# A change to a kernel

A Trainium2 kernel in raw Bass. Each change is traced through the code before it is run; then its result is given, and at the end why.

## The inputs

The reference program's inputs, by name, type and shape:

~~~text
L0_attn_hidden_states: float32 [4, 256, 512]
L0_attn_Wqkv: float32 [512, 544]
L0_attn_Wo: float32 [512, 512]
L0_ffn_qweight_gu: uint32 [64, 2752]
L0_ffn_qzeros_gu: uint32 [4, 344]
L0_ffn_scales_gu: float32 [4, 2752]
L0_ffn_g_idx_gu: int32 [512]
L0_ffn_qweight_down: uint32 [172, 512]
L0_ffn_qzeros_down: uint32 [10, 64]
L0_ffn_scales_down: float32 [10, 512]
L0_ffn_g_idx_down: int32 [1376]
~~~

## The kernel

This version passes the check below. Parts that the changes do not touch are left out, as marked.

~~~python
from contextlib import ExitStack
import numpy as np
import concourse.bass as bass
from concourse import mybir
F32 = mybir.dt.float32
F32R = mybir.dt.float32r
I32 = mybir.dt.int32
U8 = mybir.dt.uint8
BF16 = mybir.dt.bfloat16
ALU = mybir.AluOpType
ACT = mybir.ActivationFunctionType
AX_X = mybir.AxisListType.X
P = 128
# ... lines 14 to 19 left out
class Steps:
# ... lines 21 to 25 left out
    def wait(self):
        self.eng.wait_ge(self.sem, self.base + self.n)
def macaron_block(nc, x_in, w_qkv, w_o, qw_gu, qz_gu, sc_gu, gi_gu, qw_d, qz_d, sc_d, gi_d, out):
    B, S, D = x_in.shape
    T = B * S
    HD = (w_qkv.shape[1] - D) // 2
    NH = D // HD
    F = qw_d.shape[0] * 8
    G_GU, G_D = sc_gu.shape[0], sc_d.shape[0]
    TT = T // P
    KT = D // P
    NJ = (F + P - 1) // P
# ... lines 38 to 41 left out
    NO = NH // 8
    NU = 3 * NO
# ... lines 44 to 58 left out
    q_rows = nc.dram_tensor("q_rows", (B, 2, P, KT * S), F32, kind="Internal").ap()
# ... lines 60 to 62 left out
    def place(name, shape, dt, size):
        t = nc.alloc_sbuf_tensor_at(name, shape, dt, offset=at[0])
        n = int(np.prod(shape[1:])) * size
        at[0] += (n + 63) // 64 * 64
        return t
    x = place("x", [P, TT, D], F32, 4)
    w_near = place("w_near", [P, 2, KT, 2, SECW[0]], F32R, 4)
    w_d = place("w_d", [P, NJ, 2, D], F32R, 4)
    xt_at = at[0]
    xt = place("xt", [P, 2, KT, HALF], F32R, 4)
    xn = place("xn", [P, 2, D], F32, 4)
    ident = place("ident", [P, P], F32, 4)
    swap = place("swap", [P, P], F32, 4)
    ident_b = place("ident_b", [P, P], BF16, 2)
    causal = place("causal", [P, P], BF16, 2)
    pid = place("pid", [P, 4], I32, 4)
    pmask = place("pmask", [P, 8], F32, 4)
    kmask = place("kmask", [P, 2], F32, 4)
    slope = place("slope", [P, 2, NS], F32, 4)
    slope_in = place("slope_in", [P, NS], F32, 4)
    shifts = place("shifts", [P, 2], I32, 4)
    low4 = place("low4", [P, 4], U8, 1)
    graw = place("graw", [P, 2 * KT], I32, 4)
    gidx = place("gidx", [P, KT + NJ], I32, 4)
    gneg = place("gneg", [P, KT + NJ], I32, 4)
    stats = place("stats", [P, 4, 6], F32, 4)
    mv = place("mv", [P, TT, 2], F32, 4)
# ... lines 90 to 96 stand in the diff
    wf = place("wf", [P, 2, D], F32, 4)
    zs = [place(f"zs{n}", [P, KT, 2, w], U8, 1) for n, w in enumerate(SECW)]
    at[0] = max(at[0], dq_at + 4 * (KT * (D + 9 * HD) + KT * D + KT * S))
    ff_at = at[0] = (at[0] + 255) // 256 * 256
    sil = place("sil", [P, 2, HALF], F32, 4)
    hf = place("hf", [P, 2, HALF], F32, 4)
    hs = place("hs", [P, 2, 2, HALF], F32R, 4)
    tail_at = at[0]
    w_mid = place("w_mid", [P, 2, KT, 2, SECW[1]], F32R, 4)
    w_far = place("w_far", [P, 2, KT, 2, SECW[2]], F32R, 4)
    w_sec = (w_near, w_mid, w_far)
    top = at[0]
    at[0] = ff_at
    zw = place("zw", [64, WPR], I32, 4)
    zi = place("zi", [64, F], I32, 4)
    z8 = place("z8", [64, F], U8, 1)
    assert at[0] <= tail_at
    at[0] = dq_at
    wqkv = place("wqkv", [P, KT, D + 9 * HD], F32, 4)
    wo = place("wo", [P, KT, D], F32, 4)
    xa = place("xa", [P, KT, S], F32, 4)
    assert at[0] <= ff_at
    at[0] = ff_at
    pt_b = place("pt_b", [P, 4, 2, S], F32, 4)
    at_t = place("at_t", [P, 2, KT, S], F32, 4)
    assert at[0] <= tail_at
# ... lines 123 to 144 left out
    with ctx:
        bank = [ctx.enter_context(nc.psum_tensor(f"bank{n}", [P, 512], F32)) for n in range(6)]
# ... lines 147 to 180 left out
        nmr_ok = sem("shift_ready")
# ... lines 182 to 217 left out
        a_mt = sem("max_transposed")
        a_mhi = sem("max_hi_ready")
        a_mlo = sem("max_lo_ready")
        m_in = [sem(f"max_rows_placed{b}") for b in range(B)]
        a_st = sem("shifted_scores_t_done")
        a_exp = sem("exp_done")
        a_sel = sem("exp_masked")
        a_near = sem("first_keys_times_v")
        a_pv = sem("all_keys_times_v")
        a_even = sem("even_heads_taken")
        a_odd = sem("odd_heads_added")
        a_sw = sem("sums_swapped")
        a_norm = sem("attn_normed")
        a_y = sem("attn_projected")
        a_x = sem("attn_x_updated")
        stored = sem("out_stored")
        block = ctx.enter_context(nc.Block())
        def tile_no(kind, s, t):
            return {"ffn": 4 * s + t + (8 if s >= 2 else 0), "attn": 8 + 2 * s + t}[kind]
        def jt(s, p):
            return ROWS1[p] if s == 1 else p
        def score_units(b, n):
            if b == 0:
                return [(1, 4 + n)] if 1 <= n < 8 else []
            if b == 1 and n < 9:
# ... lines 243 to 250 stand in the diff
            return bank[5] if s < 2 else bank[1 if (s, p) == (2, 1) else 7]
        def acc(s, t):
            return bank[t] if s < 2 else bank[(4, 2, 3, 5)[t]]
        def fill_steps(n):
            count = (0, 0, 2, 0, 2, 2, 0, 2, 2, 0, 2, 2, 2)
            return range(sum(count[:n]), sum(count[:n + 1]))
        def ln_bank(b, t):
            return bank[6 + t] if b == 0 else (bank[7 - t] if b == 1 else bank[t])
        def kv_bank(b):
            return bank[6 + b] if b < 2 else bank[0]
        def q_bank(b, h):
            return bank[6 + h] if b == 0 else (bank[7 - h] if b == 1 else bank[1 - h])
        def out_bank(b, t):
            return (bank[1 - t], bank[t], bank[4 + t], bank[t])[b]
        def normed(b):
            return xa if b == B - 1 else at_t[:, (b + 1) % 2, :, :]
        def section(j):
            n = 0 if j < SEC[1] else (1 if j < SEC[2] else 2)
            return n, slice((j - SEC[n]) * P, (j - SEC[n]) * P + jw(j))
        def w_gu(part, kt, gu, j):
            n, cols = section(j)
            return w_sec[n][:, part, kt, gu, cols]
        def gu_weights(part, j):
            n, cols = section(j)
            return w_sec[n][:, part, :, :, cols]
# ... lines 276 to 282 left out
        def _(sp):
            def load_raw(j):
                if j >= 3:
                    sp.wait_ge(gu_w, j - 2)
                for e in range(2):
                    src = bass.AP(qw_gu.tensor, j * P, [[2 * F, D // 8], [F, 2], [1, jw(j)]])
                    dst = raw[64 * e:64 * e + 64, j % 3, 0:2 * jw(j)].rearrange("p (g n) -> p g n", g=2)
                    sp.dma_start(dst, src).then_inc(raw_in[j % 3], 16)
            def load_raw_d(j):
                if j >= 2:
                    sp.wait_ge(d_w, j - 1)
                src = bass.AP(qw_d.tensor, j * (P // 8) * D, [[D, jw(j) // 8], [0, 8], [1, D]])
                sp.dma_start(raw_d[0:jw(j), j % 2, :], src).then_inc(raw_d_in[j % 2], 16)
# ... lines 296 to 344 left out
            def constant_rows(b):
                dst = qp[b][:, :, :].bitcast(F32).rearrange("p h q -> p (h q)")
                for s in range(2):
                    sp.dma_start(dst[64 * s + 16:64 * s + 32, :], slope_rows[s]).then_inc(q_in[b], 16)
# ... lines 349 to 355 left out
            def q_to_rows(b, h):
                sp.wait_ge(q_out[b], 64 if b == 1 else 32 * (h + 1))
                dst = qp[b][:, :, :].bitcast(F32).rearrange("p (o m) q -> p o (m q)", o=NO)
                for s in range(2):
                    for row0, part in ((0, 0), (32, 1), (48, 0)):
                        src = bass.AP(q_rows.tensor, ((2 * b + part) * P + HD * s) * KT * S + 2 * h * S,
                                      [[KT * S, HD], [2 * HD * KT * S, NO], [1, 2 * S]])
                        rows = dst[64 * s + row0:64 * s + row0 + HD, :, 2 * h * S:2 * (h + 1) * S]
                        sp.dma_start(rows, src).then_inc(q_in[b], 16)
# ... lines 365 to 386 left out
            sp.wait_ge(a_st, 2 * NU)
# ... lines 388 to 392 left out
            sp.wait_ge(a_st, 2 * NU * B)
# ... lines 394 to 407 left out
        def _(pool):
# ... lines 409 to 416 left out
            st.wait()
# ... lines 418 to 421 left out
            def groups(cols, count):
                g, neg = gidx[:, cols], gneg[:, cols]
                st.did(nc.gpsimd.tensor_scalar(neg, g, 0.0, float(count), ALU.is_lt, ALU.mult))
                st.wait()
                st.did(nc.gpsimd.tensor_tensor(g, neg, g, ALU.add))
                st.wait()
# ... lines 428 to 436 left out
            def gather_down(j):
                row = bass.IndirectOffsetOnAxis(ap=gidx[0:jw(j), KT + j:KT + j + 1], axis=0)
                dst = w_d[0:jw(j), j, :, :].rearrange("p a n -> p (a n)")[:, 0:D + D // 4].bitcast(F32)
                nc.gpsimd.indirect_dma_start(dst, None, d_rows, row).then_inc(d_gathered[j], 16)
            pool.wait_ge(gi_sel, 2)
            groups(slice(0, KT), G_GU)
            st.wait()
# ... lines 444 to 451 left out
            st.wait()
# ... lines 453 to 482 left out
            st.wait()
            st.did(nc.gpsimd.affine_select(out=kconst[:, :], in_=kconst[:, :], compare_op=ALU.is_ge, fill=0.0,
                                           base=3 * STEP, pattern=[[1, S]], channel_multiplier=-STEP))
            st.wait()
# ... lines 487 to 492 left out
            st.wait()
            far = vp[:, :, :, :, :].rearrange("p b t u d -> p (b t u d)")[:, 0:S]
            st.did(nc.gpsimd.tensor_scalar(far, kconst[:, :], kmask[:, 0:1], kmask[:, 1:2], ALU.is_ge, ALU.mult))
            st.did(nc.gpsimd.tensor_scalar(kconst[:, :], kconst[:, :], pmask[:, 2:3], pmask[:, 3:4], ALU.mult,
                                           ALU.add))
            st.wait()
# ... lines 499 to 501 left out
            for b in range(B):
                for n in range(NU):
                    o, u = divmod(n, 3)
                    pool.wait_ge(a_exp, 2 * (NU * b + n) + 2)
# ... lines 506 to 511 left out
                                            channel_multiplier=-1).then_inc(a_sel, 1)
        @block.scalar
        def _(act):
            gu3 = sc_gu.rearrange("r (g n) -> r g n", g=2)
            def scale_rows(n, cols, src):
                act.dma_start(s_rows[n].rearrange("r (g n) -> r g n", g=2)[:, :, cols], gu3[:, :, src])\
                    .then_inc(s_ok[n], 16)
            act.dma_start(zw[0:2 * G_GU, :], qz_gu.rearrange("r (g w) -> (r g) w", g=2)).then_inc(z_in, 16)
            for e in range(2):
                act.dma_start(graw[64 * e:64 * e + 64, :], gi_gu.rearrange("(r k) -> r k", k=2 * KT))\
                    .then_inc(gi_in, 16)
            scale_rows(0, slice(0, SECW[0]), slice(0, SECW[0]))
            act.dma_start(zw[32:32 + G_D, 0:D // 8], qz_d).then_inc(zd_in, 16)
            whole = F // P
            act.dma_start(gidx[:, KT:KT + whole], gi_d[0:whole * P].rearrange("(j p) -> p j", p=P),
                          allow_slow_non_contiguous=True)\
                .then_inc(gi_d_in, 16)
            act.wait_ge(gi_zeroed, 1)
            act.dma_start(gidx[0:F - whole * P, KT + whole:KT + NJ],
                          gi_d[whole * P:F].rearrange("(j p) -> p j", j=1),
                          allow_slow_non_contiguous=True).then_inc(gi_d_in, 16)
            scale_rows(1, slice(0, SECW[1]), slice(SEC[1] * P, SEC[2] * P))
            scale_rows(2, slice(0, SECW[2]), slice(SEC[2] * P, F))
            act.dma_start(d_rows[:, 0:D], sc_d).then_inc(d_rows_ok, 16)
            def xt_high(s, t):
                act.wait_ge(tr_ok, tile_no("ffn", s, t) + 1)
# ... lines 538 to 549 stand in the diff
                nc.scalar.copy(gu_weights(0, j), gu_product(j)).then_inc(gu_hi, 1)
            def d_high(j):
                act.wait_ge(d_w, j + 1)
                nc.scalar.copy(d_weights(0, j), wf[0:jw(j), j % 2, :]).then_inc(d_hi, 1)
            def silu(s, p):
                n = NJ * s + p
                act.wait_ge(gate_ok, n + 1)
                if n >= 2:
                    act.wait_ge(h_ok, n - 1)
                if n == 0:
                    for done in z_ok:
                        act.wait_ge(done, 16)
                    act.wait_ge(d_rows_ok, 32)
                nc.scalar.activation(sil[0:jw(jt(s, p)), n % 2, :], gate_bank(s, p)[0:jw(jt(s, p)), :], ACT.Silu)\
                    .then_inc(sil_ok, 1)
            def h_high(s, p):
                n = NJ * s + p
                act.wait_ge(h_ok, n + 1)
                if n >= 2:
                    act.wait_ge(down_ok, n - 1)
                if (s, p) == (2, 1):
                    act.wait_ge(a_y, 2 * (B - 1))
                nc.scalar.copy(hs[0:jw(jt(s, p)), n % 2, 0, :], hf[0:jw(jt(s, p)), n % 2, :]).then_inc(h_hi, 1)
            def x_copy(b, t):
                act.wait_ge(tr_ok, tile_no("attn", b, t) + 1)
                nc.scalar.copy(xa[:, :, t * P:(t + 1) * P],
# ... lines 576 to 582 left out
            def q_high(b, h):
# ... lines 584 to 586 left out
                src = q_bank(b, h)[:, :].rearrange("p (m q) -> p m q", m=2)
                nc.scalar.activation(qst[:, 0, 2 * h:2 * h + 2, :], src, ACT.Copy, scale=HD ** -0.5)\
# ... lines 589 to 600 left out
            def exps(b, n):
                o, u = divmod(n, 3)
                g, e = NO * b + o, NU * b + n
# ... lines 604 to 607 left out
                for s in range(2):
                    act.wait_ge(a_st, 2 * e + s + 1)
                    dst = pt[o % 2][:, 2 * u:2 * u + 2, s, :] if u < 2 else pt_far[:, :, s, :]
                    src = bank[4 + s][:, :].rearrange("p (h q) -> p h q", h=2 if u < 2 else 4)
                    nc.scalar.activation(dst, src, ACT.Exp).then_inc(a_exp, 1)
            def even_heads(g):
# ... lines 614 to 617 left out
                for dst, m in ((num, 4), (den, 5)):
                    nc.scalar.activation(dst[:, :], bank[2][:, 0:S], ACT.Copy, scale=pmask[:, m:m + 1])\
# ... lines 620 to 645 left out
                h_high(1, j)
                if j == NJ - 2:
                    max_high(0)
                if j == 2:
                    act.wait_ge(d_lo, NJ)
                    x_copy(0, 0)
                    x_copy(0, 1)
                if j == 3:
                    act.wait_ge(spilled, 32)
                    act.wait_ge(up_ok, NJ + 4)
                    q_high(0, 0)
                    q_high(0, 1)
                if j == 4:
                    k_high(0)
                    x_copy(1, 0)
                    x_copy(1, 1)
                if j == 5:
                    q_high(1, 0)
                    q_high(1, 1)
                if j == 6:
                    k_high(1)
            act.wait_ge(hot_ok, 1)
            nc.scalar.activation(hot[:, 0:1], hot[:, 1:2], ACT.Exp)
            def between(b, n):
                if (b, n) in ((0, 1), (0, 7)):
                    x_copy(2 + (n == 7), 0)
# ... lines 672 to 678 stand in the diff
                if (b, n) == (0, 8):
# ... lines 680 to 685 stand in the diff
                        xt_high(2, t)
                        act_xn(2, t + 2)
                if (b, n) == (B - 1, 0):
                    for t in range(2, 4):
                        xt_high(2, t)
            act.wait_ge(up_ok, 2 * NJ)
            for b in range(B):
                for n in range(NU):
                    g = NO * b + n // 3 - 1
# ... lines 695 to 701 stand in the diff
                        even_heads(g)
                    between(b, n)
            nc.scalar.activation(hot[:, 0:1], hot[:, 1:2], ACT.Silu)
            act.wait_ge(a_near, NO * B)
            silu(2, 0)
            even_heads(NO * B - 1)
            h_high(2, 0)
            for j in range(1, NJ):
                silu(2, j)
                h_high(2, j)
            for t in range(4):
                xt_high(3, t)
            for j in range(NJ):
                silu(3, j)
                h_high(3, j)
        @block.vector
        def _(dve):
            st = Steps(dve, dve_step)
            def moments(tiles):
                for t in tiles:
                    st.did(nc.vector.bn_stats(stats[:, t % 4, :], x[:, t, :]))
                st.wait()
                for t in tiles:
                    st.did(nc.vector.bn_aggr(mv[:, t, :], stats[:, t % 4, :]))
            def rstd_seed(half, lo=0, hi=4):
                a, u, y = nwt[:, 0, lo:hi], nwt[:, 1, lo:hi], rstd[:, 4 * half + lo:4 * half + hi]
                st.wait()
                st.did(nc.vector.tensor_scalar(a, mv[:, 4 * half + lo:4 * half + hi, 1], EPS, None, ALU.add))
                st.wait()
                st.did(nc.vector.tensor_scalar(u.bitcast(I32), a.bitcast(I32), 1, None,
                                               ALU.logical_shift_right))
                st.wait()
                st.did(nc.vector.tensor_scalar(y.bitcast(I32), u.bitcast(I32), -1.0, float(0x5f3759df),
                                               ALU.mult, ALU.add))
                st.did(nc.vector.tensor_scalar(a, a, -0.5, None, ALU.mult))
            def rstd_step(half, lo=0, hi=4):
                a, u, y = nwt[:, 0, lo:hi], nwt[:, 1, lo:hi], rstd[:, 4 * half + lo:4 * half + hi]
                st.wait()
                st.did(nc.vector.tensor_tensor(u, y, y, ALU.mult))
                st.wait()
                st.did(nc.vector.tensor_tensor(u, u, a, ALU.mult))
                st.wait()
                st.did(nc.vector.scalar_tensor_tensor(out=y, in0=u, scalar=1.5, in1=y, op0=ALU.add,
                                                      op1=ALU.mult))
            def rstds(half):
                rstd_seed(half)
                for _ in range(3):
                    rstd_step(half)
                st.wait()
            def xn_tile(n, tile, spread=False):
                if n >= 2:
                    dve.wait_ge(tr_ok, n - 1)
                dst, src = xn[:, n % 2, :], x[:, tile, :]
                if spread:
                    dst = dst.rearrange("p (k e r) -> p k e r", k=KT, e=2)
                    src = src.rearrange("p (r k e) -> p k e r", k=KT, e=2)
                nc.vector.tensor_scalar(dst, src, mv[:, tile, 0:1],
                                        rstd[:, tile:tile + 1], ALU.subtract, ALU.mult).then_inc(xn_ok, 1)
            def xt_low(s, t):
                dve.wait_ge(xt_hi, 4 * s + t + 1)
                src = tr_bank(s, t)[:, :].rearrange("p (k n) -> p k n", k=KT)
                nc.vector.tensor_tensor(xt[:, 1, :, t * P:(t + 1) * P], src,
                                        xt[:, 0, :, t * P:(t + 1) * P].bitcast(F32), ALU.subtract)\
                    .then_inc(xt_lo, 1)
            def ffn_xn(s, t):
                xn_tile(tile_no("ffn", s, t), 4 * (s % 2) + t, spread=True)
            def gu_weight(j):
# ... lines 769 to 776 left out
                st.wait()
# ... lines 778 to 781 left out
                st.wait()
                nc.vector.tensor_tensor(w, w, gu_weights(0, j).bitcast(F32), ALU.mult).then_inc(gu_w, 1)
# ... lines 784 to 787 left out
            def d_weight(j):
# ... lines 789 to 795 left out
                st.wait()
# ... lines 797 to 799 left out
                st.wait()
                nc.vector.tensor_tensor(w, w, d_weights(0, j).bitcast(F32), ALU.mult).then_inc(d_w, 1)
# ... lines 802 to 805 left out
            def h_mul(s, p):
# ... lines 807 to 811 left out
                nc.vector.tensor_tensor(hf[0:jw(jt(s, p)), n % 2, :], sil[0:jw(jt(s, p)), n % 2, :],
                                        up_bank(s, p)[0:jw(jt(s, p)), :], ALU.mult).then_inc(h_ok, 1)
# ... lines 814 to 819 left out
            def ffn_out(s, tiles=range(4)):
                for t in tiles:
                    dve.wait_ge(*((sum_ok, 3 * s + t + 1) if t < 3 else (down_ok, NJ * (s + 1))))
                    r = x[:, 4 * (s % 2) + t, :]
                    nc.vector.scalar_tensor_tensor(out=r, in0=acc(s, t)[:, :], scalar=0.5, in1=r,
                                                   op0=ALU.mult, op1=ALU.add).then_inc(x_upd, 1)
# ... lines 826 to 831 left out
            def unpack(n, rows, lo, hi):
                z = zi[rows, 8 * lo:8 * hi].rearrange("p (w e) -> p w e", e=8)
                for e in range(8):
                    nc.vector.tensor_scalar(z[:, :, e], zw[rows, lo:hi], 4 * e, 15,
# ... lines 836 to 848 left out
            st.wait()
            for t in range(4):
                st.did(nc.vector.bn_aggr(mv[:, t, :], stats[:, t, :]))
            rstds(0)
            ffn_xn(0, 0)
            ffn_xn(0, 1)
            for t in range(4):
                xt_low(0, t)
                if t < 2:
                    ffn_xn(0, t + 2)
# ... lines 859 to 864 left out
            for j in range(NJ):
# ... lines 866 to 874 left out
                else:
                    d_weight(j)
                    for t in range(2):
                        xt_low(1, t)
                        ffn_xn(1, t + 2)
# ... lines 880 to 888 left out
                if j in (NJ - 4, NJ - 3):
                    rstd_step(1)
                if j == NJ - 2:
                    rstd_step(1)
                    st.wait()
                    ffn_xn(1, 0)
                    ffn_xn(1, 1)
# ... lines 896 to 898 left out
            def partition_masks():
# ... lines 900 to 906 left out
                st.wait()
# ... lines 908 to 910 left out
                st.wait()
                for col, src, value in ((0, 6, 0.0), (1, 6, 3.0), (2, 7, 8.0), (3, 7, 9.0), (4, 5, 0.0)):
                    st.did(nc.vector.tensor_scalar(pmask[:, col:col + 1], pmask[:, src:src + 1], value, None,
                                                   ALU.is_equal))
                st.did(nc.vector.tensor_scalar(pmask[:, 6:7], pmask[:, 6:7], 2.0, None, ALU.is_equal))
                st.wait()
                st.did(nc.vector.tensor_tensor(pmask[:, 0:1], pmask[:, 0:1], pmask[:, 6:7], ALU.add))
                st.wait()
                nc.vector.tensor_tensor(pmask[:, 0:1], pmask[:, 0:1], pmask[:, 1:2], ALU.subtract)\
                    .then_inc(masks_ok, 1)
            def key_steps():
                row, thr, far = pid[:, 1:2], kmask[:, 0:1], kmask[:, 1:2]
                st.did(nc.vector.tensor_scalar(row, pid[:, 0:1], 63, 0, ALU.bitwise_and, ALU.logical_shift_right))
                st.wait()
                st.did(nc.vector.tensor_copy(thr, row))
                st.wait()
                st.did(nc.vector.tensor_scalar(far, thr, 20.0, -1e30, ALU.is_ge, ALU.mult))
                st.did(nc.vector.tensor_scalar(pmask[:, 7:8], thr, 28.0, None, ALU.is_lt))
                st.wait()
                nc.vector.tensor_tensor(far, far, pmask[:, 7:8], ALU.mult).then_inc(masks_ok, 1)
                nc.vector.tensor_scalar(thr, thr, -19.0 - P / STEP, float(STEP), ALU.add, ALU.mult)\
                    .then_inc(masks_ok, 1)
            def slope_table():
# ... lines 934 to 942 left out
                st.wait()
# ... lines 944 to 946 left out
                st.wait()
# ... lines 948 to 950 left out
            def tables():
# ... lines 952 to 955 left out
                st.wait()
# ... lines 957 to 959 left out
            def maxima(b, k):
                o, u = divmod(k, 3)
                e = NU * b + k
# ... lines 963 to 970 left out
            def max_low(b):
                dve.wait_ge(a_mhi, b + 1)
                nc.vector.tensor_tensor(two[0:NH, 1, :], bank[6][0:NH, 0:S], two[0:NH, 0, :].bitcast(F32),
                                        ALU.subtract).then_inc(a_mlo, 1)
            def q_low(b, h):
                dve.wait_ge(a_qhi, 2 * b + h + 1)
                src = q_bank(b, h)[:, :].rearrange("p (m q) -> p m q", m=2)
                nc.vector.scalar_tensor_tensor(out=qst[:, 1, 2 * h:2 * h + 2, :], in0=src, scalar=HD ** -0.5,
                                               in1=qst[:, 0, 2 * h:2 * h + 2, :].bitcast(F32),
                                               op0=ALU.mult, op1=ALU.subtract).then_inc(a_qlo, 1)
            def k_low(b):
# ... lines 982 to 984 left out
                if b == 3:
                    dve.wait_ge(a_st, 2 * NU)
# ... lines 987 to 991 left out
                src = kv_bank(b)
                st.did(nc.vector.scalar_tensor_tensor(out=rest, in0=src[:, 0:S], scalar=pmask[:, 1:2],
                                                      in1=kconst[:, :], op0=ALU.mult, op1=ALU.add))
                for u in range(2):
                    nc.vector.tensor_copy(vp[:, b % 3, :, u, u * HD:(u + 1) * HD],
                                          src[:, S:S + 2 * HD].rearrange("p (t d) -> p t d", t=2))\
                        .then_inc(a_vp, 1)
                st.wait()
                nc.vector.scalar_tensor_tensor(out=kp[:, b % 3, :], in0=two[:, 0, :].bitcast(F32),
                                               scalar=pmask[:, 0:1], in1=rest, op0=ALU.mult, op1=ALU.add)\
                    .then_inc(a_kp, 1)
            def odd_heads(g):
                dve.wait_ge(a_even, 2 * g + 2)
                for dst, m in ((num, 5), (den, 4)):
                    nc.vector.scalar_tensor_tensor(out=dst[:, :], in0=bank[2][:, S:2 * S],
                                                   scalar=pmask[:, m:m + 1], in1=dst[:, :],
                                                   op0=ALU.mult, op1=ALU.add).then_inc(a_odd, 1)
            def normalise(g, half):
                b, o = divmod(g, NO)
                if half == 0:
# ... lines 1012 to 1014 left out
                cols = slice(half * P, half * P + P)
                ps = bank[3][:, (g % 2) * S + half * P:(g % 2) * S + half * P + P]
                st.did(nc.vector.reciprocal(den[:, cols], ps))
                st.wait()
                nc.vector.tensor_tensor(normed(b)[:, o, cols], num[:, cols], den[:, cols], ALU.mult)\
# ... lines 1020 to 1024 left out
            for j in range(NJ):
                def units(slot):
                    k = 4 * (j - 6) + slot - 3
                    if 0 <= k < NU:
# ... lines 1029 to 1031 left out
                units(0)
                h_mul(1, j)
                units(1)
# ... lines 1035 to 1051 left out
                    dve.wait_ge(up_ok, NJ + 4)
                    q_low(0, 0)
                    q_low(0, 1)
                if j == 4:
                    k_low(0)
                if j == 5:
                    q_low(1, 0)
                    q_low(1, 1)
                if j == 6:
                    k_low(1)
                units(2)
                if j == NJ - 2:
                    max_low(0)
                else:
                    units(3)
            ffn_out(1, range(2))
            dve.wait_ge(x_upd, 6)
            moments(range(4, 6))
            rstd_seed(1, 0, 2)
            for _ in range(3):
                rstd_step(1, 0, 2)
            st.wait()
            for t in range(2):
                xn_tile(tile_no("attn", 2, t), 4 + t)
            maxima(1, 4)
            ffn_out(1, range(2, 4))
# ... lines 1078 to 1087 stand in the diff
                        moments(range(6, 8))
                        rstd_seed(1, 2, 4)
                    if n in (3, 4, 5):
                        rstd_step(1, 2, 4)
                    if n == 5:
                        st.wait()
                        xn_tile(tile_no("attn", 3, 0), 6)
                        xn_tile(tile_no("attn", 3, 1), 7)
                if (b, n) in ((1, 8), (1, 11)):
                    attn_out(0, int(n == 11))
# ... lines 1098 to 1105 stand in the diff
                if (b, n) in ((1, 9), (2, 1), (2, 7), (2, 9)):
                    tile = {(1, 9): 0, (2, 1): 1, (2, 7): 2, (2, 9): 3}[b, n]
# ... lines 1108 to 1144 stand in the diff
                    after(b, n)
            normalise(NO * B - 2, 0)
            normalise(NO * B - 2, 1)
            h_mul(2, 0)
            odd_heads(NO * B - 1)
            h_low(2, 0)
            attn_out(B - 2, 0)
            normalise(NO * B - 1, 0)
            normalise(NO * B - 1, 1)
            h_mul(2, 1)
            attn_out(B - 2, 1)
            h_low(2, 1)
            h_mul(2, 2)
            h_low(2, 2)
            attn_out(B - 1, 0)
            attn_out(B - 1, 1)
            for j in range(3, NJ):
                h_mul(2, j)
                h_low(2, j)
                if j == NJ - 4:
                    dve.wait_ge(a_x, TT)
                    moments(range(4, 8))
                if j == NJ - 3:
                    rstds(1)
                    ffn_xn(3, 0)
                    ffn_xn(3, 1)
            for t in range(4):
                xt_low(3, t)
                if t < 2:
                    ffn_xn(3, t + 2)
# ... lines 1175 to 1180 left out
        def _(pe):
# ... lines 1182 to 1187 left out
            def ffn_transposes(s, t):
                if s == 1 and t == 0:
                    pe.wait_ge(gu_lo, NJ)
                if s == 2 and t == 0:
                    pe.wait_ge(a_x, 4)
                if s >= 1 and t >= 2:
                    pe.wait_ge(xt_lo, 4 * s + t - 1)
                transposes(tile_no("ffn", s, t), tr_bank(s, t))
# ... lines 1196 to 1259 left out
            def project_q(b, h, steps=range(8)):
                if steps[0] == 0:
                    pe.wait_ge(a_xt, 2 * b + 2)
                    if h == 1 and b in (1, 2):
                        pe.wait_ge(a_kp, 2 * b - 1)
                        pe.wait_ge(a_vp, 4 * b - 2)
                for n in steps:
                    m, k = divmod(n, KT)
                    ins = nc.tensor.matmul(q_bank(b, h)[:, m * S:(m + 1) * S],
                                           wqkv[:, k, (2 * h + m) * P:(2 * h + m + 1) * P], xa[:, k, :],
                                           start=(k == 0), stop=(k == KT - 1))
                if steps[-1] == 7:
                    ins.then_inc(a_q, 1)
            def scores(b, k):
                o, u = divmod(k, 3)
                if k == 0:
                    pe.wait_ge(q_in[b], 16 * 14)
                    pe.wait_ge(a_kp, b + 1)
                    if b == 0:
                        pe.wait_ge(tables_ok, 2)
                        pe.wait_ge(a_qlo, 4)
                        pe.wait_ge(a_kp, 2)
                        pe.wait_ge(a_vp, 4)
                    else:
                        pe.wait_ge(a_mlo, b)
                else:
                    pe.wait_ge(a_max, 2 * (NU * b + k))
                heads = 4 if u == 0 else 2
                for s in range(2):
                    ps = bank[6 + s][:, :].rearrange("p (h n) -> p h n", h=heads)
                    nc.tensor.matmul(ps[:, :, 4 * P // heads - P:], ident_b[:, :],
                                     causal[:, :].unsqueeze(1).to_broadcast([P, heads, P]),
                                     start=True, stop=False, skip_group_check=True)
                for i in range(heads):
                    for s in range(2):
                        rows = slice(64 * s, 64 * s + 64)
                        w = 4 * P // heads
                        h = 4 * o + i if u == 0 else 4 * o + 2 * u - 2 + i
                        ins = nc.tensor.matmul(bank[6 + s][:, i * w:(i + 1) * w],
                                               qp[b][rows, h, min(u, 1) * P:(min(u, 1) + 1) * P],
                                               kp[rows, b % 3, 0:w], start=False, stop=(i == heads - 1),
                                               skip_group_check=True)
                        if i == heads - 1:
                            ins.then_inc(a_s, 1)
            def max_transposes(b):
                pe.wait_ge(a_max, 2 * NU * (b + 1))
                for t in range(2):
                    ins = nc.tensor.transpose(bank[6][0:NH, t * P:(t + 1) * P], nm[:, t, :], ident[:, :])
                ins.then_inc(a_mt, 1)
            def shifted_scores(b, n):
                o, u = divmod(n, 3)
                e = NU * b + n
                if n == 0:
                    pe.wait_ge(m_in[b], 32)
                if e >= 1:
                    pe.wait_ge(a_exp, 2 * e)
                else:
                    pe.wait_ge(h_ok, 2 * NJ)
                heads = 2 if u < 2 else 4
                for s in range(2):
                    rows = slice(64 * s, 64 * s + 64)
                    if u < 2:
                        w, q = kp[rows, b % 3, 0:P], qp[b][rows, 4 * o + 2 * u:4 * o + 2 * u + 2, :]
                    else:
                        w, q = kp[rows, b % 3, P:S], qp[b][rows, 4 * o:4 * o + 4, P:S]
                    nc.tensor.matmul(bank[4 + s][:, :].rearrange("p (h q) -> p h q", h=heads), w, q, start=True, stop=True)\
                        .then_inc(a_st, 1)
# ... lines 1327 to 1339 left out
            def far_values(g):
                b, o = divmod(g, NO)
                pe.wait_ge(a_sel, 3 * g + 3)
                for u in range(2):
                    for i in range(4):
                        ins = nc.tensor.matmul(bank[2][32 * i:32 * i + 32, u * S + P:(u + 1) * S],
                                               vp[:, b % 3, 1, u, :], pt_far[:, i, u, :],
                                               start=False, stop=True, skip_group_check=True)
                ins.then_inc(a_pv, 1)
            def swap_sums(g):
                pe.wait_ge(a_odd, 2 * g + 2)
                if g >= 2:
                    pe.wait_ge(a_norm, 2 * (g - 1))
                nc.tensor.matmul(bank[3][:, (g % 2) * S:(g % 2) * S + S], swap[:, :], den[:, :], start=True,
                                 stop=True).then_inc(a_sw, 1)
            def project_out(b, t, steps):
                pe.wait_ge(a_norm, 2 * (NO * b + steps[-1]) + t + 1)
                for k in steps:
                    ins = nc.tensor.matmul(out_bank(b, t)[:, :], normed(b)[:, k, t * P:(t + 1) * P],
                                           wo[:, k, :], start=(k == 0), stop=(k == KT - 1))
                if steps[-1] == KT - 1:
                    ins.then_inc(a_y, 1)
            def between(b, n):
                if (b, n) in ((0, 1), (0, 7)):
                    if n == 1:
                        pe.wait_ge(x_upd, 6)
                    else:
                        pe.wait_ge(a_qlo, 6)
                    for t in range(2):
                        transposes(tile_no("attn", 2 + (n == 7), t), ln_bank(2, t))
# ... lines 1370 to 1378 stand in the diff
                    for q, step in enumerate(range(4, 12) if b == 1 else (1, 2, 2, 4, 4, 5, 6, 7)):
                        if step == n:
                            t, k = divmod(q, 4)
                            if k == 0 and b == 1:
                                pe.wait_ge(*((a_kp, 4) if t else (a_qlo, 7)))
                                pe.wait_ge(a_vp, 8 * t)
# ... lines 1385 to 1399 stand in the diff
            for t in range(2, 4):
                ffn_transposes(0, t)
            for j in range(NJ):
                gate_up(0, j, 0)
                gate_up(0, j, 1)
                if j + 1 == NJ:
                    ffn_transposes(1, 0)
                    ffn_transposes(1, 1)
                if j >= 1:
                    down(0, j - 1)
            ffn_transposes(1, 2)
            ffn_transposes(1, 3)
            down(0, NJ - 1)
            for j in range(NJ):
                def unit(slot):
                    k = 4 * (j - 6) + slot - 3
                    if 0 <= k < NU:
                        scores(0, k)
                    if j == NJ - 1:
                        scores(1, slot)
                gate_up(1, j, 0)
                if j == 2:
                    pe.wait_ge(xt_lo, 8)
                    for t in range(2):
                        transposes(tile_no("attn", 0, t), ln_bank(0, t))
                if j == 3:
                    pe.wait_ge(aw_in, 16 * 12)
                    pe.wait_ge(w_zeros, 2)
                    project_q(0, 0)
                    project_q(0, 1)
                if j == 4:
                    project_kv(0)
                    pe.wait_ge(a_qlo, 2)
                    transposes(tile_no("attn", 1, 0), ln_bank(1, 0))
                if j == 5:
                    project_q(1, 0)
                if j == 6:
                    project_kv(1)
                unit(0)
                gate_up(1, j, 1)
                unit(1)
                if j >= 1:
                    down(1, j - 1, range(2))
                    unit(2)
# ... lines 1444 to 1449 stand in the diff
                    pe.wait_ge(a_vp, 2)
                    transposes(tile_no("attn", 1, 1), ln_bank(1, 1))
                if j == 5:
                    project_q(1, 1)
                if j == NJ - 2:
                    max_transposes(0)
# ... lines 1456 to 1485 stand in the diff
            far_values(NO * B - 1)
            pe.wait_ge(a_exp, 2 * NU * B)
            project_out(B - 2, 0, range(KT))
            gate_up(2, 2, 0)
            swap_sums(NO * B - 1)
            gate_up(2, 2, 1)
            project_out(B - 2, 1, range(KT))
            down(2, 0)
            pe.wait_ge(sil_ok, 2 * NJ + 2)
            project_out(B - 1, 0, range(KT))
            down(2, 1)
            pe.wait_ge(h_ok, 2 * NJ + 2)
            project_out(B - 1, 1, range(KT))
            for j in range(3, NJ):
                gate_up(2, j, 0)
                gate_up(2, j, 1)
                if j == NJ - 1:
                    pe.wait_ge(a_x, TT)
                    ffn_transposes(3, 0)
                    ffn_transposes(3, 1)
                down(2, j - 1)
            ffn_transposes(3, 2)
            ffn_transposes(3, 3)
            down(2, NJ - 1)
            for j in range(NJ):
# ... lines 1511 to 1534 left out
~~~

## The check

Each version is built for the chip and then run in the instruction-level simulator with its race detector on. The run must end, and the outputs must be finite and agree with the reference within bounds. A version can fail by a data race, a semaphore race, a deadlock, NaN or inf, wrong values, a read of memory that it has not written, or a refusal by the build. The simulator fills memory that was never written with NaN and refuses most reads of bytes that still belong to an earlier tile. The race detector takes semaphore waits and drains, with what follows from them, as order. Queue order serves between TensorE's matmuls and transposes, except in the row-tile case below; on another engine it does not order a compute instruction's write after an earlier compute instruction's read, whatever the distance. It also counts as data races, when nothing orders them, two engines on one PSUM bank and 32-partition quadrant, reads included; two matmuls from different row tiles of one tiling mode into one bank and quadrant; and two Pool instructions in which different Q7 cores both read or both write the same 16 partitions, the cores being counted from each operand's start partition. A wait on an engine's compute instruction covers its earlier compute instructions. Most reads of SBUF or PSUM bytes last written under another tensor's name are refused, padding included.

## Change 1, to the kernel above

~~~diff
--- before.py
+++ after.py
@@ -90,7 +90,7 @@
     hot = place("hot", [P, 2], F32, 4)
     rstd = place("rstd", [P, TT], F32, 4)
     nwt = place("nwt", [P, 2, 4], F32, 4)
-    nmr = place("nmr", [P, 2], F32, 4)
+    nmr = place("nmr", [P, 4], F32, 4)
     dq_at = at[0]
     raw = place("raw", [P, 3, 2 * P], I32, 4)
     raw_d = place("raw_d", [P, 2, D], I32, 4)
@@ -243,8 +243,10 @@
                 k = 4 * (n // 3) + (0, 2, 3)[n % 3]
                 return [(2, k), (2, k + 1)] if n % 3 == 0 else [(2, k)]
             if b == 1:
-                return {10: [(3, 0)], 11: [(3, 1), (3, 2)]}.get(n, [])
-            return [(3, 3 + n)] if b == 2 and n < 9 else []
+                return {10: [(3, 0), (3, 1)], 11: [(3, 2), (3, 3)]}.get(n, [])
+            return [(3, 4 + n)] if b == 2 and n < 8 else []
+        def max_step(b):
+            return (8, 9, 8, NU)[b]
         def gate_bank(s, p):
             return bank[4] if s < 2 else bank[0 if (s, p) == (2, 1) else 6]
         def up_bank(s, p):
@@ -538,12 +540,12 @@
                 src = tr_bank(s, t)[:, :].rearrange("p (k n) -> p k n", k=KT)
                 nc.scalar.copy(xt[:, 0, :, t * P:(t + 1) * P], src).then_inc(xt_hi, 1)
             def act_xn(s, t):
-                act.wait_ge(nmr_ok, 1)
+                act.wait_ge(nmr_ok, t // 2 + 1)
                 act.wait_ge(tr_ok, tile_no("ffn", s, t) - 1)
                 tile = 4 * (s % 2) + t
                 dst = xn[:, t % 2, :].rearrange("p (k e r) -> p k e r", k=KT, e=2)
                 src = x[:, tile, :].rearrange("p (r k e) -> p k e r", k=KT, e=2)
-                nc.scalar.activation(dst, src, ACT.Identity, bias=nmr[:, t - 2:t - 1],
+                nc.scalar.activation(dst, src, ACT.Identity, bias=nmr[:, t:t + 1],
                                      scale=rstd[:, tile:tile + 1]).then_inc(xn_ok, 1)
             def gu_high(j):
                 act.wait_ge(gu_w, j + 1)
@@ -672,7 +674,7 @@
                     x_copy(2 + (n == 7), 1)
                 if (b, n) in ((0, 4), (0, 6), (0, 11)):
                     q_high(2 + (n == 11), int(n == 6))
-                if (b, n) == (1, 2):
+                if (b, n) == (1, 1):
                     q_high(3, 1)
                 if (b, n) in ((0, 2), (1, 3)):
                     k_high(b + 2)
@@ -680,6 +682,9 @@
                     max_high(1)
                 if (b, n) in ((0, 9), (1, 9)):
                     max_to_rows(b + 1)
+                if (b, n) == (B - 2, NU - 2):
+                    act_xn(2, 0)
+                    act_xn(2, 1)
                 if (b, n) == (B - 2, NU - 1):
                     act.wait_ge(a_st, 2 * NU * (B - 1))
                     for t in range(2):
@@ -695,7 +700,7 @@
                     late = n == NU - 1 and b < B - 1
                     if n % 3 == 2 and g >= 0 and not late:
                         even_heads(g)
-                    if n == 9 and 1 <= b < B - 1:
+                    if b >= 1 and n == max_step(b):
                         max_high(b + 1)
                     exps(b, n)
                     if late:
@@ -1078,10 +1083,12 @@
             def between(b, n):
                 if (b, n) in ((0, 4), (0, 6), (0, 11)):
                     q_low(2 + (n == 11), int(n == 6))
-                if (b, n) == (1, 2):
+                if (b, n) == (1, 1):
                     q_low(3, 1)
                 if (b, n) in ((0, 2), (1, 3)):
                     k_low(b + 2)
+                if b + 1 < B and n == max_step(b):
+                    max_low(b + 1)
                 if b == 0:
                     if n == 2:
                         dve.wait_ge(x_upd, 8)
@@ -1098,8 +1105,11 @@
                 if (b, n) in ((B - 2, NU - 1), (B - 1, 0)):
                     for t in range(2):
                         xt_low(2, 2 * (b - B + 2) + t)
-                if n == (8 if b == 0 else 9) and b + 1 < B:
-                    max_low(b + 1)
+            def shift(lo):
+                st.wait()
+                nc.vector.scalar_tensor_tensor(out=nmr[:, lo:lo + 2], in0=mv[:, lo:lo + 2, 0], scalar=-1.0,
+                                               in1=rstd[:, lo:lo + 2], op0=ALU.mult, op1=ALU.mult)\
+                    .then_inc(nmr_ok, 1)
             def after(b, n):
                 if (b, n) in ((2, 5), (2, 8)):
                     attn_out(1, int(n == 8))
@@ -1108,37 +1118,33 @@
                     dve.wait_ge(a_x, tile + 1)
                     moments(range(tile, tile + 1))
                 if b == B - 2:
-                    if n == 1:
+                    if n == 2:
                         rstd_seed(0, 0, 2)
-                    if n in (2, 4):
-                        rstd_step(0, 0, 2)
                     if n == 4:
                         rstd_step(0, 0, 2)
+                        rstd_step(0, 0, 2)
                     if n == 6:
-                        st.wait()
-                        ffn_xn(2, 0)
+                        rstd_step(0, 0, 2)
+                        shift(0)
                     if n == 9:
                         rstd_seed(0, 2, 4)
                     if n == 10:
-                        ffn_xn(2, 1)
                         for _ in range(3):
                             rstd_step(0, 2, 4)
-                        st.wait()
-                        nc.vector.scalar_tensor_tensor(out=nmr[:, :], in0=mv[:, 2:4, 0], scalar=-1.0,
-                                                       in1=rstd[:, 2:4], op0=ALU.mult, op1=ALU.mult)\
-                            .then_inc(nmr_ok, 1)
+                        shift(2)
             for b in range(B):
                 for n in range(NU):
                     units = score_units(b, n)
                     g = NO * b + n // 3
                     if n % 3 == 2 and g >= 1:
                         odd_heads(g - 1)
-                    for unit in units[:-1]:
+                    first = 1 if n % 3 == 0 else max(len(units) - 1, 0)
+                    for unit in units[:first]:
                         maxima(*unit)
                     if n % 3 == 0 and g >= 2:
                         normalise(g - 2, 0)
                     between(b, n)
-                    for unit in units[-1:]:
+                    for unit in units[first:]:
                         maxima(*unit)
                     if n % 3 == 0 and g >= 2:
                         normalise(g - 2, 1)
@@ -1370,9 +1376,10 @@
                 if b == 0 and n in (3, 4, 5, 6):
                     h, half = divmod(n - 3, 2)
                     project_q(2, h, range(4 * half, 4 * half + 4))
-                if (b, n) in ((0, 8), (0, 10), (1, 0), (1, 2)):
-                    h, half = b, int(n in (10, 2))
-                    project_q(3, h, range(4 * half, 4 * half + 4))
+                if (b, n) in ((0, 8), (0, 10)):
+                    project_q(3, 0, range(4 * (n // 10), 4 * (n // 10) + 4))
+                if (b, n) == (1, 0):
+                    project_q(3, 1)
                 if (b, n) in ((0, 2), (1, 3)):
                     project_kv(b + 2)
                 if b in (1, 2):
@@ -1385,15 +1392,13 @@
                             if k == 0 and b == 2:
                                 pe.wait_ge(a_x, 2)
                             project_out(b - 1, t, range(k, k + 1))
-                if (b, n) in ((B - 2, NU - 2), (B - 2, NU - 1)):
-                    ffn_transposes(2, n - NU + 2)
-                if (b, n) == (B - 1, 0):
-                    for t in range(2, 4):
-                        ffn_transposes(2, t)
+                if (b, n) in ((B - 2, NU - 1), (B - 1, 0)):
+                    for t in range(2):
+                        ffn_transposes(2, 2 * (b - B + 2) + t)
                 if b == B - 1:
                     fill(n)
-                if (b, n) == (0, 8):
-                    max_transposes(1)
+                if b + 1 < B and n == max_step(b):
+                    max_transposes(b + 1)
             pe.wait_ge(consts, 1)
             for t in range(2):
                 ffn_transposes(0, t)
@@ -1444,6 +1449,8 @@
                     if j == NJ - 1:
                         down(1, j, range(2))
                         unit(3)
+                    if j == NJ - 1:
+                        shifted_scores(0, 0)
                     down(1, j - 1, range(2, 4))
                 if j == 4:
                     pe.wait_ge(a_kp, 1)
@@ -1456,30 +1463,29 @@
                 elif j < NJ - 2:
                     unit(3)
             scores(1, 4)
+            shifted_scores(0, 1)
             down(1, NJ - 1, range(2, 4))
             for b in range(B):
                 for n in range(NU):
-                    shifted_scores(b, n)
+                    if b == 0 and 2 <= n + 1 < NU:
+                        shifted_scores(0, n + 1)
                     g = NO * b + n // 3
                     units = score_units(b, n)
-                    if n == 0:
-                        for unit in units[:-1]:
-                            scores(*unit)
+                    first = 1 if n % 3 == 0 else max(len(units) - 1, 0)
+                    if n % 3 == 1 and g >= 1:
+                        far_values(g - 1)
+                    for unit in units[:first]:
+                        scores(*unit)
                     if n % 3 == 0:
                         if g >= 2:
                             swap_sums(g - 2)
                         if g >= 1:
                             near_values(g - 1)
-                        if n == 9 and 1 <= b < B - 1:
-                            max_transposes(b + 1)
-                    if n % 3 == 1 and g >= 1:
-                        far_values(g - 1)
-                    if n > 0:
-                        for unit in units[:-1]:
-                            scores(*unit)
                     between(b, n)
-                    for unit in units[-1:]:
+                    for unit in units[first:]:
                         scores(*unit)
+                    if b >= 1:
+                        shifted_scores(b, n)
             swap_sums(NO * B - 2)
             near_values(NO * B - 1)
             fill(NU)
~~~

### Trace

1. The hunks in order.
 - `nmr`: [P, 2] becomes [P, 4].
 - `score_units`: batch 3's units move to (1,10), (1,11) and (2,0..7). `max_step` is new.
 - `act_xn`: waits `nmr_ok` at `t // 2 + 1` and takes its bias from `nmr[:, t:t + 1]`.
 - ACT `between`: `q_high(3, 1)` moves to (1,1). `act_xn(2, 0)` and `act_xn(2, 1)` are added at (2,10).
 - ACT loop: `max_high(b + 1)` at `max_step(b)`.
 - DVE `between`: `q_low(3, 1)` at (1,1), and `max_low` at `max_step`. `shift(lo)` is new.
 - DVE `after` and loop: rstd steps are moved, and units are split at `first`.
 - PE `between`: `project_q(3, 1)` is whole at (1,0), the transposes are regrouped, and `max_transposes` goes to `max_step`.
 - PE phase 1: `shifted_scores(0, 0)` and `(0, 1)` are issued early (banks 4, 5; `a_st`).
 - PE loop: batch 0 issues `shifted_scores(0, n + 1)` first. For b >= 1 `shifted_scores(b, n)` becomes the last call of the trip.

2. Sizes. `out_bank` has four entries, so B = 4. The row offsets 0, 32, 48 with `HD` rows give HD = 16. `divmod(q, 4)` gives KT = 4 and D = 512, so NH = 32, NO = 4, NU = 12. In phase 1, k = 11 falls at j = 9, slot 2, and `max_transposes(0)` stands at j = NJ - 2, so NJ = 11.

3. Space: `place` rounds to 64 bytes. `nmr` goes from 8 bytes to 16, and both round to 64. Nothing after it moves.

4. Are all score units still issued once and in order? Batch 1: k = 5..11 at (0,1..7), after k = 0..4 in phase 1. Batch 2: (1,0) gives k = 0, 1, then up to k = 11 at (1,8). Batch 3: 0, 1 at (1,10); 2, 3 at (1,11); 4..11 at (2,0..7). The set is complete.

5. Maxima steps. Batch 1's last unit is at (0,7), with the transpose at (0,8). Batch 2's is at (1,8), transpose at (1,9). Batch 3's is at (2,7), transpose at (2,8). `scores(3, 0)` at (1,10) needs `a_mlo` >= 3, given by `max_low(2)` at (1,9). For that, ACT runs `max_high(2)` ahead of `exps(1, 9)`, so it does not need the shifted scores of that trip.

6. Early shifted scores. Do banks 4 and 5 still have readers at j = 10? `shifted_scores(0, 0)` waits `h_ok` >= 2 * NJ = 22. That covers `h_mul(1, 10)`, the last reader of bank 5, and through it the Silu read of bank 4. `m_in[0]` comes from DMAs whose issue is in left-out lines. `shifted_scores(0, 1)` waits `a_exp` >= 2, from `exps(0, 0)`; ACT's printed wait ahead of it is `up_ok` >= 22, already issued on PE. The printed lines show no cycle here.

7. `nmr`: `shift(0)` writes columns 0, 1 and `shift(2)` columns 2, 3, each with an `nmr_ok` increment. `act_xn(2, t)` waits 1 for t = 0, 1 and 2 for t = 2, 3. Both `shift` calls are on DVE, so the count is ordered. `st.wait()` covers the last `rstd_step`. `scalar_tensor_tensor` on two [P, 2] inputs with an immediate has the same form as before. This closes.

8. The PE order for b >= 1 can now hold `shifted_scores(b, n)` behind the trip's scores. Can those scores wait for something that needs `exps(b, n)`? Trips are taken one by one.

 Trip (1,1): units = [(2,2)], first = 0. `scores(2, 2)` needs maxima through (2,1), which DVE does in trip (1,0). DVE's `q_low(3, 1)` waits for ACT's `q_high` after `exps(1, 1)`, but PE does not need it before `shifted_scores(1, 1)`. It runs.

 Trip (1,3): units = [(2,4), (2,5)], first = 1. PE's `scores(2, 5)` needs `maxima(2, 4)`, which DVE does ahead of its `between`. `k_low(3)` comes later. It runs.

 Trip (1,8): `scores(2, 11)` needs `maxima(2, 10)` from trip (1,7). ACT's `even_heads` at n = 8 is not late and precedes `exps(1, 8)`; its `far_values` was issued at (1,7). It runs.

 Trip (1,10): first = max(2 - 1, 0) = 1. PE issues `scores(3, 0)`, then `between`, then `scores(3, 1)`, which needs `maxima(3, 0)`. DVE issues that at the head of its trip (1,10), where no `odd_heads` stands. It runs, and `shifted_scores(1, 10)` takes `a_st` to 2 * 23 = 46.

9. Trip (1,11): units = [(3,2), (3,3)], n % 3 = 2, first = 1.
 - PE: `scores(3, 2)` waits `a_max` >= 2 * (36 + 2) = 76, met by `maxima(3, 1)` in DVE's trip (1,10). Then comes `between`. Then `scores(3, 3)` waits `a_max` >= 2 * (36 + 3) = 78, which needs `maxima(3, 2)`. Only after that come `if b >= 1:` and `shifted_scores(1, 11)`.
 - DVE: the trip starts with `if n % 3 == 2 and g >= 1: odd_heads(g - 1)`, where g = 4 + 3 = 7. `odd_heads(6)` waits `a_even` >= 2 * 6 + 2 = 14. `maxima(3, 2)` follows it in the same queue.
 - ACT: g = 4 + 3 - 1 = 6 and `late = n == NU - 1 and b < B - 1` is true. So `even_heads(6)` is skipped before `exps` and runs only after `exps(1, 11)`. `even_heads` adds two per group, so 14 needs this call.
 - `exps(1, 11)` has e = 23 and waits `a_st` >= 47. `shifted_scores(1, 11)` alone brings that.

10. Does any line break the ring? `a_max` at 78 could come early only if another maxima call lay ahead of `odd_heads(6)`; DVE's trip (1,10) ends with `maxima(3, 1)`, and its `after` for (1,10) has no maxima among the printed lines. `a_even` has only `even_heads`. The old PE trip put `shifted_scores(b, n)` first, so `exps(1, 11)` did not depend on that trip's scores; the new one moves it behind `scores(3, 3)`. The ring is PE `scores(3, 3)` → DVE `maxima(3, 2)` behind `odd_heads(6)` → ACT `even_heads(6)` behind `exps(1, 11)` → PE `shifted_scores(1, 11)` behind `scores(3, 3)`. Each queue is in order, so none can pass.

11. Other places. Trip (0,11): batch 0's `shifted_scores(0, 11)` was issued at (0,10), and there are no units. Trip (2,11) has no units; its transposes read xn tiles made by ACT at (2,10), before `exps(2, 11)`. `project_q(3, 1)` starts at (1,0) as before, and its reader's order on `a_q` is kept. No nearer fault appears in the printed lines.

12. Weighing: the ring of step 10 holds on every schedule, because it rests only on in-order queues and counted waits. It is met in trip (1,11), in the middle of attention, before any output is stored. No race or wrong value was found ahead of it. The run should stop with PE, DVE and ACT waiting on each other.

Verdict before the run: it deadlocks (chance of passing: 3 in 100).

### Result

The version deadlocked.

~~~text
DeadlockException: Deadlock detected!
simulate(): machine quiescent with 66 timeline(s) still parked — deadlock:
  core 0 I-1033: parked on SemWait { wait: SyncWait { sync_type: semaphore, id: 214, ant_name: Some("shifted_scores_t_done"), wait_mode: sem_ge_imm, wait_value: Some(47), wait_reg: None }, receive_overhead_ns: 8 }
  core 0 I-2349: parked on SemWait { wait: SyncWait { sync_type: semaphore, id: 219, ant_name: Some("even_heads_taken"), wait_mode: sem_ge_imm, wait_value: Some(14), wait_reg: None }, receive_overhead_ns: 7 }
[cut]
~~~

## Trying a fix

Steps 9 and 10 found this ring: the first line is ACT's `exps(1, 11)` wanting `shifted_scores_t_done` 47, the second DVE's `odd_heads(6)` wanting `even_heads_taken` 14. The list is cut before PE's wait. `shifted_scores(b, n)` must precede the units left after `first`.

~~~diff
--- before.py
+++ after.py
@@ -1483,8 +1483,8 @@
                             near_values(g - 1)
                     between(b, n)
+                    if b >= 1:
+                        shifted_scores(b, n)
                     for unit in units[first:]:
                         scores(*unit)
-                    if b >= 1:
-                        shifted_scores(b, n)
             swap_sums(NO * B - 2)
             near_values(NO * B - 1)
~~~

In trip (1,11) PE now raises `a_st` to 48 before `scores(3, 3)`, so `exps(1, 11)`, `even_heads(6)`, `odd_heads(6)` and `maxima(3, 2)` follow in turn. Counts and space stay as they were. In every other trip the moved call waits only for earlier `exps` or placed maxima. The remaining risk is a fault after this stop, in the regrouped transposes or `fill`, or a race not yet reported. A pass is likelier than not. Chance of passing: 80 in 100.

The patched version passed the check.

The pass confirms that the order cures the ring, in the simulator; it was not run on a chip. "must precede the units left after `first`" is too wide: the ring needed it in trip (1, 11) alone, and by the printed lines `maxima(3, 2)` ahead of `odd_heads(6)` on DVE would also open it (not run; most of `maxima` is left out). The patch gives up, in every trip with b >= 1 and such units, their place ahead of `shifted_scores(b, n)`.

## Why change 1 failed

The deciding rule comes from the code: counted waits in in-order queues, so a call that raises a count may not stand behind one that waits, through other engines, for that count. The old kernel had the same `late`, but called `shifted_scores(b, n)` first in each trip, so `exps(1, 11)` hung on none of that trip's scores. A chip would hang too (not run); the Trainium skill's page on debugging hangs lists unsatisfiable semaphore waits as a cause.

The trace in hindsight. The forecast before the run was right; steps 9 and 10 decided it, and they hold. The contents of `even_heads` and `maxima` are partly left out, so their increments were inferred from the printed waits. The first run settles that the early `shifted_scores(0, 0)` and `(0, 1)` of step 6 do not stop it before trip (1, 11). What step 11 says of trip (2, 11) was not settled by that run; the patched version keeps those lines and `late`, and its pass bears the step out.

To carry over. When a producer is moved later in one engine's queue, list what every call now ahead of it waits for, and follow those waits through the other engines' queues, including the trips where a conditional such as `late` changes the order.
